# A change to a kernel

A Trainium2 kernel in raw Bass. Each change is traced through the code before it is run; then its result is given, and at the end why.

## The inputs

The reference program's inputs, by name, type and shape:

~~~text
L0_attn_x: float32 [4, 1024, 1024]
L0_attn_wq_w: float32 [1024, 1024]
L0_attn_wq_b: float32 [1024]
L0_attn_wk_w: float32 [1024, 256]
L0_attn_wk_b: float32 [256]
L0_attn_wv_w: float32 [1024, 256]
L0_attn_wv_b: float32 [256]
L0_attn_wo_w: float32 [1024, 1024]
L0_attn_wo_b: float32 [1024]
L0_ffn_router_w: float32 [4, 1024]
L0_ffn_A: float32 [4, 16, 1024]
L0_ffn_B: float32 [4, 1024, 16]
L0_c: float32 [4, 1024]
L0_wmod: float32 [1024, 6144]
~~~

## The kernel

This version passes the check below. Parts that the changes do not touch are left out, as marked.

~~~python
import math
from contextlib import ExitStack
from dataclasses import dataclass
from typing import Any
import concourse.bass as bass
from concourse import mybir
ALU = mybir.AluOpType
ACT = mybir.ActivationFunctionType
F32 = mybir.dt.float32
F32R = mybir.dt.float32r
BF16 = mybir.dt.bfloat16
AX_X = mybir.AxisListType.X
P = 128
EPS = 1e-5
GATE_FLOOR = 0.25
def is_int(i, value):
    return isinstance(i, int) and i == value
# ... lines 18 to 34 left out
    v_out: Any
AHEAD = 22
# ... lines 37 to 42 stand in the diff
    bo: Any
    ga: Any
    mod_rows: Any
    down: Any
    up_w: Any
# ... lines 48 to 53 stand in the diff
    mod_in: Any
    down_in: Any
    up_w_in: Any
    up_in: Any
    up_step: Any
# ... lines 59 to 65 stand in the diff
    S = NTOK // NB
    KT = D // P
    NKV = w_k.shape[1]
    HD = 32
    REP = D // NKV
    G = NKV // HD
    E = 4
    R = lora_out.shape[0] // E
# ... lines 74 to 76 left out
    assert S == 2 * BLK and REP * HD == P and KT == 8 and NBLK == 8 and G == 8
    NIT = NB * G
    q_hi_d = nc.dram_tensor("q_hi_d", (NIT, P, S), F32, kind="Internal").ap()
    q_lo_d = nc.dram_tensor("q_lo_d", (NIT, P, S), F32, kind="Internal").ap()
# ... lines 81 to 87 stand in the diff
        def keep(name, shape, dt):
            return whole.enter_context(nc.sbuf_tensor(name, shape, dt))
        def sem(name):
            return whole.enter_context(nc.semaphore(name))
        ident = keep("ident", [P, P], F32)
        q_at = -(-nc.sbuf_base // 32) * 32
        q_st = keep("q_st", [3 * HD + 2, 4, 2, S], F32R)
        k_at = q_at + 8 * S * 4
        k_st = keep("k_st", [3 * HD + 2, 2, S], F32R)
        two_sum = keep("two_sum", [P, 4, 512], F32)
        m_at = k_at + 2 * S * 4 + 4 * 512 * 4
        m_hi = keep("m_hi", [16, P], F32R)
        m_lo = keep("m_lo", [16, P], F32R)
        assert nc.sbuf_base == m_at + 2 * P * 4
        mx = keep("mx", [P, 2, 16], F32)
        s_ps = whole.enter_context(nc.psum_tensor("s_ps", [P, 2, S], F32))
        ahead = Ahead(q_st, k_st, mx, m_hi, m_lo, s_ps, [sem(f"q_in{u}") for u in range(4)],
                      [sem(f"k_in{u}") for u in range(2)], sem("s_ready"), sem("max_done"), sem("m_turned"),
                      sem("m_hi_done"), sem("m_lo_done"), sem("m_in"),
                      [sem(f"qk_out{s}") for s in range(2)], [sem(f"v_out{s}") for s in range(2)])
        project(nc, x, w_q, w_k, w_v, b_q, b_k, b_v, c_t, w_mod, ident_in, ident,
                q_hi_d, q_lo_d, k_hi_d, k_lo_d, v_d, mod_raw_d, mod_gate_d, ahead, q_at, k_at, m_at)
        wo_hi = keep("wo_hi", [P, KT, D], F32R)
        wo_at = nc.sbuf_base
# ... lines 112 to 122 stand in the diff
                    at("bo", [P, D], F32, p_at + 4 * D * 4), at("ga", [P, NB, D], F32, p_at + 7 * D * 4),
# ... lines 124 to 136 stand in the diff
            def _(sp):
                attention[0](sp)
                ending[0](sp)
            @block.gpsimd
            def _(pool):
                attention[1](pool)
                ending[1](pool)
            @block.scalar
            def _(act):
                attention[2](act)
                ending[2](act)
            @block.vector
            def _(dve):
                attention[3](dve)
                ending[3](dve)
            @block.tensor
            def _(pe):
                attention[4](pe)
                ending[4](pe)
def project(nc, x, w_q, w_k, w_v, b_q, b_k, b_v, c_t, w_mod, ident_in, ident,
            q_hi_d, q_lo_d, k_hi_d, k_lo_d, v_d, mod_raw_d, mod_gate_d, ahead, q_at, k_at, m_at):
    NTOK, D = x.shape
    NB = c_t.shape[2]
    KT = D // P
    NKV = w_k.shape[1]
    KVT = NKV // P
    HD = 32
    G = NKV // HD
# ... lines 165 to 194 left out
    for kt in range(KT):
# ... lines 196 to 203 left out
    RING = [("mod", 0, kt) for kt in range(KT)]
    for kt in range(KT // 2):
# ... lines 206 to 209 left out
    def loaded(item):
        at = RING.index(item)
# ... lines 212 to 236 left out
    with ExitStack() as ctx:
        def sb(name, shape, dt):
            return ctx.enter_context(nc.sbuf_tensor(name, shape, dt))
        def sem(name):
            return ctx.enter_context(nc.semaphore(name))
        def at(name, shape, dt, offset):
            return nc.alloc_sbuf_tensor_at(name, shape, dt, offset=offset)
# ... lines 244 to 283 left out
        x_in = sem("x_in")
# ... lines 285 to 306 left out
        with nc.Block() as block:
            @block.sync
            def _(sp):
                def fetch(half):
                    if not is_int(half, 0):
                        sp.wait_ge(turned, half * KT)
                    sp.dma_start(xn[:, :, :], x[bass.ds(half * HALF, HALF), :].rearrange("(t p) d -> p t d", p=P))\
                      .then_inc(x_in, 16)
                sp.dma_start(cs[:, :, :], c_t).then_inc(small_in, 16)
                sp.dma_start(ident[:, :], ident_in).then_inc(small_in, 16)
                sp.dma_start(bias_qk[:, 0:QG], b_q).then_inc(small_in, 16)
                sp.dma_start(bias_qk[:, QG:QK], b_k).then_inc(small_in, 16)
                sp.dma_start(bias_v[:, :], b_v.partition_broadcast(P)).then_inc(small_in, 16)
                def load(item):
                    at = RING.index(item)
# ... lines 322 to 330 left out
                    if item[0] == "mod":
                        half, kt = item[1:]
                        src = w_mod_t[:, kt, 0:2 * D].rearrange("p (v c n) -> p v c n", v=2, c=2)[:, :, half]
# ... lines 334 to 350 left out
                def do(i, b, par, evs, vec):
                    cols = slice(par * BLK, (par + 1) * BLK)
                    for ev in evs:
# ... lines 354 to 405 left out
                        elif ev == ("mod", 1):
                            sp.wait_ge(row_ready, vec + 1)
                            for j in range(4):
                                src = slice(32 * j, 32 * j + 25, 8)
                                for d, t in ((mod_raw_d, mrow), (mod_gate_d, mgate)):
                                    dst = d.rearrange("v b n -> (v b) n")[bass.ds(vec * NB, NB),
                                                                          j * HALF:(j + 1) * HALF]
                                    sp.dma_start(dst, t[src, :]).then_inc(row_out, 16)
# ... lines 414 to 483 left out
            def _(dve):
# ... lines 485 to 488 left out
                nc.vector.reciprocal(ce[:, :, :], cr[:, :, :]).then_inc(c_step, 1)
                dve.wait_ge(c_step, 2)
                nc.vector.tensor_tensor(cr[:, :, :], cs[:, :, :], ce[:, :, :], ALU.mult).then_inc(c_step, 1)
                dve.wait_ge(c_step, 3)
                nc.vector.tensor_copy(c_rep[:, :, :].rearrange("p k (b r) -> p k b r", b=NB),
                                      cr[:, :, :].unsqueeze(3).broadcast_to([P, KT, NB, 8])).then_inc(c_done, 1)
                def do(i, b, par, evs, vec):
                    for ev in evs:
                        if ev[0] == "stats":
                            half = i * 2 + (2 + ev[1])
                            xs = normed(i, ev[1])
                            if not is_int(i, -1):
                                dve.wait_ge(x_in, half * 16)
                            else:
                                dve.wait_ge(x1_in if ev[1] else x_in, 16)
# ... lines 504 to 512 left out
                        elif ev[0] == "norm":
                            half = i * 2 + (2 + ev[1])
                            dve.wait_ge(std_done, half + 1)
                            nc.vector.reciprocal(rstd[:, :], std[:, :]).then_inc(ln_step, 1)
# ... lines 517 to 541 left out
                        elif ev[0] == "turn":
# ... lines 543 to 548 left out
                            at = b + par
                            nc.vector.tensor_scalar(h_f[:, bank, :], t_ps[:, bank, 0:HALF],
                                                    scale1[:, kt, bass.ds(at, 1)], shift[:, kt, bass.ds(at, 1)],
                                                    ALU.mult, ALU.add).then_inc(h_ready, 1)
# ... lines 553 to 566 left out
                        elif ev[0] == "scores":
# ... lines 568 to 571 left out
                            nc.vector.tensor_reduce(ahead.mx[:, e // 16, e % 16:e % 16 + 1], ahead.s_ps[:, e % 2, :],
                                                    AX_X, ALU.max).then_inc(ahead.max_done, 1)
# ... lines 574 to 595 left out
            def _(pe):
# ... lines 597 to 615 left out
                def do(i, b, par, evs, vec):
                    for ev in evs:
# ... lines 618 to 643 left out
                        elif ev[0] == "scores":
# ... lines 645 to 655 left out
                            for n in range(2):
                                last = nc.tensor.matmul(ahead.s_ps[:, e % 2, n * BLK:(n + 1) * BLK],
                                                        ahead.q_st[0:3 * HD, pair, jj, t * P:(t + 1) * P],
                                                        ahead.k_st[0:3 * HD, 0, n * BLK:(n + 1) * BLK],
                                                        start=True, stop=True)
                            last.then_inc(ahead.s_ready, 1)
                        elif ev[0] == "negate":
                            pe.wait_ge(ahead.max_done, AHEAD - 3)
                            nc.tensor.matmul(ahead.s_ps[0:16, 0, 0:P], ahead.mx[:, 0, :], ident[:, :],
                                             start=True, stop=True).then_inc(ahead.m_turned, 1)
                        elif ev[0] == "group" and is_int(i, 0) and ev[1] < OBANKS:
                            pass
                        elif ev[0] == "group":
# ... lines 669 to 674 left out
                            bank = (par * NG + g) % OBANKS
                            for kt in range(KT):
                                for n, (h, w) in enumerate(((h_hi, w_hi), (h_hi, w_lo), (h_lo, w_hi))):
                                    begin, end = kt == 0 and n == 0, kt == KT - 1 and n == 2
                                    if g < QK:
                                        last = nc.tensor.matmul(o_ps[:, bank, :], w[:, kt, g * P:(g + 1) * P],
                                                                h[par][:, kt, :], start=begin, stop=end)
                                    else:
                                        v = g - QK
                                        last = nc.tensor.matmul(o_ps[:, bank, 0:NKV],
                                                                h[par][:, kt, v * P:(v + 1) * P],
                                                                w[:, kt, D + NKV:NW], start=begin, stop=end)
                            last.then_inc(o_ready, 1)
                        elif ev[0] == "mod":
# ... lines 689 to 699 left out
                                last.then_inc(stage_used, 1)
                stage_base = [loaded(RING[-SLOTS + slot]) for slot in range(SLOTS)]
# ... lines 702 to 708 stand in the diff
    KT = w_o.shape[0] // P
    D = w_o.shape[1]
    SCALE = float(HD) ** -0.5
    QW = 512
    NQW = S // QW
    HEADS = REP // NQW
    NPAIR = NIT * REP // HEADS
    NKT = S // P
    STEPS = NKT
    TILES = STEPS * REP
    STACK = 3 * HD
    ROWS = STACK + 2
    QR = 4
    NS = HEADS * NKT
    ADDED = (0, 1, 2, 5, 6, 7)
    SUMS = len(ADDED) - 1
    LATE = (6, 7)
# ... lines 726 to 733 stand in the diff
    FIRST = [4, 4, 4, 5, 5, 5, 5, 4, 4, 4, 4]
    assert sum(FIRST) == 3 * KT * NQW
    PIECES = KT * NQW
# ... lines 737 to 739 left out
    assert PIECES == NPAIR // QR and D == NQW * QW
    assert KT == NKT and NS == 16 and sorted(ADDED + (TWO, TWO + 1)) == list(range(NKT))
    START_PLAN = [(1, e) for e in range(AHEAD - NS, NS)] + [(2, e) for e in range(NS // 2)]
    START_STEPS = [3, 3, 2, 2, 2, 2, 2, 2]
    assert sum(START_STEPS) == len(START_PLAN)
    STEADY_PLAN = [(1, e) for e in range(NS // 2, NS)] + [(2, e) for e in range(NS // 2)]
    def below(i, value):
        return isinstance(i, int) and i < value
    def beside(pair, slot, s):
        if is_int(pair, 0):
            at = sum(START_STEPS[:s])
            part = START_PLAN[at:at + START_STEPS[s]]
# ... lines 752 to 755 left out
    def sb(name, shape, dt):
        return ctx.enter_context(nc.sbuf_tensor(name, shape, dt))
    def sem(name):
        return ctx.enter_context(nc.semaphore(name))
    q_st, k_st, mx, m_hi, m_lo, s_ps = ahead.q_st, ahead.k_st, ahead.mx, ahead.m_hi, ahead.m_lo, ahead.s_ps
# ... lines 761 to 774 stand in the diff
    m_turned, m_hi_done, m_lo_done, m_in = ahead.m_turned, ahead.m_hi_done, ahead.m_lo_done, ahead.m_in
# ... lines 776 to 784 left out
    sum_used = sem("sum_used")
    two_done = sem("two_done")
    joined = sem("joined")
    waited_pool = sem("waited_pool")
# ... lines 789 to 797 stand in the diff
        with eng.Fori(1, NPAIR // QR - 1) as n:
            for slot in range(QR):
                do(n * QR + slot, slot, n * 2 + slot // 2, n)
        for pair in range(NPAIR - QR, NPAIR):
            do(pair, pair % QR, pair // 2, PIECES - 1)
    def columns(w, n):
        return w.rearrange("p k (h c) -> p (k h) c", c=QW)[:, bass.ds(n, 1), :].rearrange("p o c -> p (o c)")
    def sync(sp):
        def load_q(pair, slot):
            for row, src in ((0, q_hi_d), (1, q_lo_d), (2, q_hi_d)):
                sp.dma_start(q_st[row * HD:(row + 1) * HD, slot, :, :].bitcast(F32),
                             src.rearrange("i (j d) s -> (i j) d s", d=HD)[bass.ds(pair * HEADS, HEADS)]
                             .rearrange("j d s -> d j s")).then_inc(q_in[slot], 16)
        def load_k(it, u):
            for row, src in ((0, k_hi_d), (1, k_hi_d), (2, k_lo_d)):
                sp.dma_start(k_st[row * HD:(row + 1) * HD, u, :].bitcast(F32), src[bass.ds(it * HD, HD), :])\
                  .then_inc(k_in[u], 16)
        def load_v(it, u):
            sp.dma_start(v_sb[:, u, :, :], v_d.rearrange("i p t c -> (i p) t c")[bass.ds(it * P, P)])\
              .then_inc(v_in[u], 16)
        def put_max(pair, slot):
            sp.wait_ge(m_lo_done, pair + 1)
            for n, part in enumerate((m_hi, m_lo)):
                sp.dma_start(q_st[STACK + n:STACK + n + 1, slot, :, :].bitcast(F32)
# ... lines 822 to 835 stand in the diff
            sp.wait_ge(ahead.v_out[s], 16 * 32 // 2)
        def do(pair, slot, it, group):
            u = slot // 2
            if not below(pair, 1):
                sp.wait_ge(st_ready, pair * TILES)
            if slot % 2 == 0 and not is_int(it, NIT - 1):
                load_k(it + 1, 1 - u)
            if below(pair, NPAIR - QR + 1) or not isinstance(pair, int):
                load_q(pair + (QR - 1), (slot + QR - 1) % QR)
            if slot % 2 == 1 and not is_int(it, NIT - 1):
                if not below(pair, 2):
                    sp.wait_ge(num_done, (pair - 1) * STEPS)
                load_v(it + 1, 1 - u)
            if is_int(pair, 0):
# ... lines 850 to 858 stand in the diff
                    sp.dma_start(meet.mod_rows[:, v, :], mod_raw_d[1 + v].rearrange("b (k p) -> (b k) p", p=P))\
# ... lines 860 to 867 stand in the diff
                sp.wait_ge(meet.a_lo_done, 1)
                for T in range(2, 4):
# ... lines 870 to 875 stand in the diff
                    sp.dma_start(meet.x_sb[:, T, :], x[T * P:(T + 1) * P, :]).then_inc(meet.x_in[T], 16)
                sp.wait_ge(sum_done, pair * SUMS + 2)
# ... lines 878 to 884 stand in the diff
                    sp.dma_start(meet.up_w[n * P // 2:(n + 1) * P // 2, :], lora_out).then_inc(meet.up_w_in, 16)
# ... lines 886 to 895 stand in the diff
            pool.wait_ge(sum_done, pair * SUMS + SUMS)
            pool.wait_ge(two_done, pair * REP + REP)
            pool.sem_inc(waited_pool, 1)
            nc.gpsimd.dma_start(p_sum[:, par, :, :].rearrange("p c q -> p (c q)"),
                                two_sum[:, :, :].rearrange("p c q -> p (c q)"), accum_op=ALU.add)\
              .then_inc(joined, 16)
        def do(pair, slot, it, group):
            if not below(pair, 1):
                join(pair - 1, (slot - 1) % 2)
            total = p_sum[:, slot % 2, :, :]
            for n, kt in enumerate(ADDED[1:]):
                if is_int(pair, NPAIR - 1) and kt in LATE:
                    continue
                pool.wait_ge(exp_done, pair * TILES + (kt * REP + REP))
                if n == 0:
                    if not below(pair, 2):
                        pool.wait_ge(sum_used, pair - 1)
                    before = p_t[:, ADDED[0], :, :]
                else:
# ... lines 915 to 932 stand in the diff
        nc.gpsimd.tensor_tensor(meet.up_f[:, :], meet.up_hi[:, 0, :].bitcast(F32), meet.up_w[:, :], ALU.mult)\
# ... lines 934 to 947 stand in the diff
            if not is_int(pair, 0):
                act.wait_ge(m_in, pair * 32)
            nc.scalar.activation(m_hi[:, :], m_ps, ACT.Copy, scale=-1.0).then_inc(m_hi_done, 1)
# ... lines 951 to 957 stand in the diff
                if not below(pair, 1):
                    act.wait_ge(num_done, (pair - 1) * STEPS + (s + 1))
                    if s in ADDED:
                        act.wait_ge(sum_done, (pair - 1) * SUMS + max(ADDED.index(s), 1))
                    else:
                        act.wait_ge(two_done, (pair - 1) * REP + REP)
# ... lines 964 to 969 left out
                for c in range(REP):
                    act.wait_ge(st_ready, pair * TILES + (s * REP + c + 1))
                    nc.scalar.activation(p_t[:, s, c, :], st_ps[:, c % 2, :], ACT.Exp, scale=SCALE)\
                      .then_inc(exp_done, 1)
                    if c == 1 and s == 0 and not below(pair, 1):
# ... lines 975 to 979 left out
    def vector(dve):
        def maximum(pair, slot, e):
            if e == 0 and not below(pair, 2):
                dve.wait_ge(m_turned, pair - 1)
            dve.wait_ge(s_ready, pair * NS + (e + 1))
            nc.vector.tensor_reduce(mx[:, slot % 2, e:e + 1], s_ps[:, e % 2, :], AX_X, ALU.max)\
              .then_inc(max_done, 1)
        def max_lo(pair):
# ... lines 988 to 990 left out
            nc.vector.scalar_tensor_tensor(m_lo[:, :], m_ps, -1.0, m_hi[:, :].bitcast(F32), ALU.mult,
                                           ALU.subtract).then_inc(m_lo_done, 1)
        def add_two(pair, c):
            dve.wait_ge(exp_done, pair * TILES + ((TWO + 1) * REP + c + 1))
            if c == 0 and not below(pair, 1):
# ... lines 996 to 1017 stand in the diff
              .then_inc(wo_lo_done, 1)
        def tile_lo(T):
            dve.wait_ge(meet.a_hi_done, T + 1)
            nc.vector.tensor_tensor(meet.a_lo[T][:, :, :], meet.a_f[:, T, :, :], meet.a_hi[T][:, :, :].bitcast(F32),
                                    ALU.subtract).then_inc(meet.a_lo_done, 1)
        def do(pair, slot, it, group):
            for s in range(STEPS):
                if s == TURN_STEP + 1 and not is_int(pair, NPAIR - 1):
                    max_lo(pair + 1)
                if s == 0 and not below(pair, 1):
# ... lines 1028 to 1035 stand in the diff
                    split(group)
                if is_int(pair, NPAIR - 2) and s == FIRST_STEP - 2:
                    tile_lo(0)
                if is_int(pair, NPAIR - 1) and s == LOW_STEP:
# ... lines 1040 to 1048 stand in the diff
            if e == 0 and n == 0:
                pe.wait_ge(q_in[slot], (pair - slot) * (48 // QR) + 48)
# ... lines 1051 to 1055 left out
            part = nc.tensor.matmul(s_ps[:, e % 2, n * QW:(n + 1) * QW],
                                    q_st[0:STACK, slot, jj, t * P:(t + 1) * P],
                                    k_st[0:STACK, slot // 2, n * QW:(n + 1) * QW],
                                    start=True, stop=True)
            if n == NQW - 1:
                part.then_inc(s_ready, 1)
        def turn_max(pair, slot):
# ... lines 1063 to 1065 left out
            elif not below(pair, 3):
                pe.wait_ge(den_taken, pair - 2)
            nc.tensor.matmul(m_ps, mx[:, slot % 2, :], ident[:, :], start=True, stop=True)\
              .then_inc(m_turned, 1)
        def scores(pair, slot, s, c):
            h, jj = c // HEADS, c % HEADS
            if not (below(pair, 1) and s == 0 and c < 2):
                pe.wait_ge(exp_done, pair * TILES + (s * REP + c - 1))
            if s == 0 and c == 0:
                pe.wait_ge(m_in, pair * 32 + 32)
            nc.tensor.matmul(st_ps[:, c % 2, :], k_st[:, slot // 2, s * P:(s + 1) * P],
                             q_st[:, slot, jj, h * QW:(h + 1) * QW], start=True, stop=True)\
              .then_inc(st_ready, 1)
        def add_num(pair, slot, s):
            pe.wait_ge(exp_done, pair * TILES + (s * REP + REP))
            if s == 0:
                if slot % 2 == 0:
                    pe.wait_ge(v_in[slot // 2], (pair - slot) * (16 // QR) + 16)
                if not below(pair, 1):
                    pe.wait_ge(num_taken, pair)
            for c in range(REP):
                last = nc.tensor.matmul(num_ps[c * HD:(c + 1) * HD, :], v_sb[:, slot // 2, s, :],
                                        p_t[:, s, c, :], start=s == 0, stop=s == NKT - 1)
            last.then_inc(num_done, 1)
        def add_sum(pair, par):
            last = is_int(pair, NPAIR - 1)
            if last:
                pe.wait_ge(sum_done, pair * SUMS + SUMS - len(LATE))
                pe.wait_ge(den_taken, NPAIR - 1)
            else:
                pe.wait_ge(joined, pair * 16 + 16)
                if is_int(pair, NPAIR - 2):
                    pe.wait_ge(den_taken, NPAIR - 2)
# ... lines 1099 to 1103 left out
            done.then_inc(sum_used, 1)
        def add_two(pair):
            pe.wait_ge(two_done, pair * REP + REP)
# ... lines 1107 to 1113 left out
            done.then_inc(two_used, 1)
        def after(pair, slot, s):
            return (pair, slot, s + 1) if s < STEPS - 1 else (pair + 1, (slot + 1) % QR, 0)
        def first_tile(begin, end):
# ... lines 1118 to 1121 left out
            terms = ((meet.a_hi[0], wo_hi), (meet.a_hi[0], wo_lo), (meet.a_lo[0], wo_hi))
            for m in range(begin, end):
                half, k, n = m // (3 * KT), m // 3 % KT, m % 3
                cols = slice(half * QW, (half + 1) * QW)
# ... lines 1126 to 1130 left out
        def do(pair, slot, it, group):
            for s in range(STEPS):
                before = (pair, slot, s - 1) if s else (pair - 1, (slot - 1) % QR, STEPS - 1)
                if not (below(pair, 1) and s == 0):
                    add_num(*before)
                if s == SUM_STEP and not below(pair, 1):
# ... lines 1137 to 1141 left out
                halves = [(item, n) for item in beside(pair, slot, s) for n in range(NQW)]
# ... lines 1143 to 1163 left out
        pairs(pe, do)
        add_num(NPAIR - 1, QR - 1, STEPS - 1)
# ... lines 1166 to 1177 stand in the diff
    NT = NTOK // P
    TPB = NT // NB
    HW = 512
    XR = 4
    def at(name, shape, dt, offset):
        return nc.alloc_sbuf_tensor_at(name, shape, dt, offset=offset)
    small_at = [q_at + 7 * D * 4]
    def small(name, shape, dt):
        begin = small_at[0]
        small_at[0] = begin + -(-4 * math.prod(shape[1:]) // 32) * 32
        assert small_at[0] <= q_at + 8 * D * 4
# ... lines 1189 to 1195 stand in the diff
    h_t = at("h_t", [P, 2, KT, P], F32, p_at + 20 * D * 4)
    xn = at("xn2", [P, D], F32, q_at + 6 * D * 4)
# ... lines 1198 to 1219 left out
    t_ps = back_ps[:, 0:2, :].rearrange("p u n -> p (u n)")
    g_ps = back_ps[:, 2, :]
    d_ps = back_ps[:, 3, :]
    MID_T = slice(P, 2 * P)
    bo_in = meet.bo_in
    mod_in = meet.mod_in
    ga_in = meet.ga_in
    down_in, up_in, up_step = meet.down_in, meet.up_in, meet.up_step
    earlier_loaded = sem("earlier_loaded")
# ... lines 1229 to 1235 stand in the diff
    o_taken = sem("o2_taken")
# ... lines 1237 to 1270 left out
    def batch(table, b):
        return table[:, bass.ds(b, 1), :].rearrange("p b n -> p (b n)")
    def sync(sp):
        for u in range(XR):
            sp.sem_inc(y_out[u], 16)
        def tables(slot):
            if slot == 1:
                sp.dma_start(earlier[:, :, :], earlier_in).then_inc(earlier_loaded, 16)
                for b in range(1, NB):
                    sp.dma_start(up_hi[:, b, :].bitcast(F32), mod_gate_d[3, b, :].partition_broadcast(2 * ER))\
                      .then_inc(up_in[1], 16)
                for b in range(2, NB):
# ... lines 1283 to 1296 stand in the diff
                tables(slot)
            old = tile_of(slot, b, t, LAG + 1)
            if old:
                store(old)
        def store(old):
            T, _, t = old
            sp.wait_ge(y_ready, T * 2 + 2)
            sp.dma_start(out[bass.ds(T * P, P), :], x1[:, t % XR, :]).then_inc(y_out[t % XR], 16)
        slots(sp, both)
        store((NT - 1, NB - 1, TPB - 1))
        for u in range(XR):
            sp.wait_ge(y_out[u], 16 * NT // XR + 16)
    def gpsimd(pool):
        def do(slot, b, t):
            now = tile_of(slot, b, t, 0)
# ... lines 1312 to 1317 stand in the diff
            if is_int(slot, 2):
                pool.wait_ge(a_lo_done, 3)
                nc.gpsimd.memset(up_lo[ER:2 * ER, :, :].bitcast(F32), 0.0).then_inc(up_step, 1)
                pool.wait_ge(up_step, 4)
                up_low(0)
            if isinstance(slot, int) and 3 <= slot < 2 + NB:
# ... lines 1324 to 1326 left out
                nc.gpsimd.tensor_tensor(up_f[:, :], up_hi[:, bb, :].bitcast(F32), up_w[:, :], ALU.mult)\
# ... lines 1328 to 1337 left out
    def scalar(act):
        def do(slot, b, t):
            now = tile_of(slot, b, t, 0)
# ... lines 1341 to 1347 stand in the diff
            if now:
# ... lines 1349 to 1357 left out
            if now:
# ... lines 1359 to 1365 stand in the diff
                                                ACT.Identity, bias=batch(shift2, bb)[:, kt:kt + 1],
# ... lines 1367 to 1377 left out
    def vector(dve):
        nc.vector.memset(eps[:, :], EPS).then_inc(consts, 1)
        dve.wait_ge(bo_in, 16)
# ... lines 1381 to 1385 left out
        def do(slot, b, t):
            now = tile_of(slot, b, t, 2)
            if now:
# ... lines 1389 to 1395 left out
                nc.vector.tensor_tensor(xs, o_ps[:, tt % 2, :], bo[:, :], ALU.add).then_inc(o_taken, 1)
                dve.wait_ge(o_taken, T + 1)
                nc.vector.tensor_tensor(xs, xs, batch(ga, bb), ALU.mult).then_inc(ln_step, 1)
                dve.wait_ge(ln_step, T * 3 + 1)
                dve.wait_ge(x_in[tt % 4], (T - tt % 4) * 4 + 16)
                nc.vector.tensor_tensor(xs, xs, x_sb[:, tt % 4, :], ALU.add).then_inc(x1_ready, 1)
# ... lines 1402 to 1409 left out
                nc.vector.reciprocal(rstd[:, :], std[:, :]).then_inc(ln_step, 1)
# ... lines 1411 to 1426 left out
            if mids:
                T = mids[0]
                at = [0]
                if is_int(T, 0):
                    dve.wait_ge(earlier_loaded, 16)
                def step(ins):
                    at[0] += 1
                    ins.then_inc(r_step, 1)
                    dve.wait_ge(r_step, T * STEPS + at[0])
# ... lines 1436 to 1588 left out
~~~

## The check

Each version is built for the chip and then run in the instruction-level simulator with its race detector on. The run must end, and the outputs must be finite and agree with the reference within bounds. A version can fail by a data race, a semaphore race, a deadlock, NaN or inf, wrong values, a read of memory that it has not written, or a refusal by the build. The simulator fills memory that was never written with NaN and refuses most reads of bytes that still belong to an earlier tile. The race detector takes semaphore waits and drains, with what follows from them, as order. Queue order serves between TensorE's matmuls and transposes, except in the row-tile case below; on another engine it does not order a compute instruction's write after an earlier compute instruction's read, whatever the distance. It also counts as data races, when nothing orders them, two engines on one PSUM bank and 32-partition quadrant, reads included; two matmuls from different row tiles of one tiling mode into one bank and quadrant; and two Pool instructions in which different Q7 cores both read or both write the same 16 partitions, the cores being counted from each operand's start partition. A wait on an engine's compute instruction covers its earlier compute instructions. Most reads of SBUF or PSUM bytes last written under another tensor's name are refused, padding included.

## Change 1, to the kernel above

~~~diff
--- before.py
+++ after.py
@@ -37,6 +37,7 @@
 @dataclass
 class Meet:
     a_f: Any
+    r_f: Any
     a_hi: Any
     a_lo: Any
     x_sb: Any
@@ -48,6 +49,8 @@
     up_f: Any
     up_hi: Any
     a_in: Any
+    r_in: Any
+    a_div_done: Any
     x_in: Any
     bo_in: Any
     ga_in: Any
@@ -59,7 +62,7 @@
     a_hi_done: Any
     a_lo_done: Any
     o_ready: Any
-    a_ready: Any
+    rden_out: Any
 def adaln_block(nc, x, w_q, w_k, w_v, w_o, b_q, b_k, b_v, b_o, lora_in, lora_out, c_t, w_mod, ident_in, earlier_in, out):
     NTOK, D = x.shape
     NB = c_t.shape[2]
@@ -81,7 +84,9 @@
     k_hi_d = nc.dram_tensor("k_hi_d", (NIT * HD, S), F32, kind="Internal").ap()
     k_lo_d = nc.dram_tensor("k_lo_d", (NIT * HD, S), F32, kind="Internal").ap()
     v_d = nc.dram_tensor("v_d", (NIT, P, S // P, HD), F32, kind="Internal").ap()
-    att_d = nc.dram_tensor("att_d", (NIT, P, S), F32, kind="Internal").ap()
+    num_d = nc.dram_tensor("num_d", (NIT, P, S), F32, kind="Internal").ap()
+    den_d = nc.dram_tensor("den_d", (NIT * REP, S), F32, kind="Internal").ap()
+    rden_d = nc.dram_tensor("rden_d", (NIT * REP, S), F32, kind="Internal").ap()
     mod_raw_d = nc.dram_tensor("mod_raw_d", (4, NB, D), F32, kind="Internal").ap()
     mod_gate_d = nc.dram_tensor("mod_gate_d", (4, NB, D), F32, kind="Internal").ap()
     with ExitStack() as whole:
@@ -112,11 +117,12 @@
         wo_lo = keep("wo_lo", [P, KT, D], F32R)
         assert nc.sbuf_base == wo_at + KT * D * 4
         wo_f = nc.alloc_sbuf_tensor_at("wo_f", [P, KT, D], F32, offset=wo_at)
+        r_f = keep("r_f", [P, KT, P], F32)
         p_at = nc.sbuf_base
         back_ps = whole.enter_context(nc.psum_tensor("back_ps", [P, 4, 512], F32))
         def at(name, shape, dt, offset):
             return nc.alloc_sbuf_tensor_at(name, shape, dt, offset=offset)
-        meet = Meet(at("a_f", [P, 2, KT, P], F32, q_at),
+        meet = Meet(at("a_f", [P, 2, KT, P], F32, q_at), r_f,
                     [at(f"a_hi{u}", [P, KT, P], F32R, q_at + (2 + 2 * u) * S * 4) for u in range(2)],
                     [at(f"a_lo{u}", [P, KT, P], F32R, q_at + (3 + 2 * u) * S * 4) for u in range(2)],
                     at("x_sb", [P, 4, D], F32, p_at),
@@ -124,13 +130,14 @@
                     at("mod_rows", [NB * KT, 2, P], F32, p_at + 22 * D * 4), at("down", [P, KT, P], F32, p_at + 5 * D * 4),
                     at("up_w", [P, D], F32, p_at + 6 * D * 4), at("up_f", [P, D], F32, p_at + 11 * D * 4),
                     at("up_hi", [P, NB, D], F32R, k_at),
-                    [sem(f"a_in{u}") for u in range(2)], [sem(f"x_in{u}") for u in range(4)], sem("bo_in"),
+                    [sem(f"a_in{u}") for u in range(2)], sem("r_in"), sem("a_div_done"),
+                    [sem(f"x_in{u}") for u in range(4)], sem("bo_in"),
                     [sem(f"ga_in{u}") for u in range(2)], sem("mod_in"), sem("down_in"), sem("up_w_in"),
                     [sem(f"up_in{u}") for u in range(2)], sem("up_step"), sem("a_hi_done"), sem("a_lo_done"),
-                    sem("o2_ready"), sem("a_ready"))
+                    sem("o2_ready"), sem("rden_out"))
         attention = attend(nc, whole, x, w_o, b_o, lora_in, lora_out, mod_raw_d, mod_gate_d, ident, wo_hi, wo_lo, wo_f,
-                           q_hi_d, q_lo_d, k_hi_d, k_lo_d, v_d, att_d, ahead, two_sum, back_ps, meet, p_at)
-        ending = finish(nc, whole, x, earlier_in, ident, wo_hi, wo_lo, att_d,
+                           q_hi_d, q_lo_d, k_hi_d, k_lo_d, v_d, num_d, den_d, rden_d, ahead, two_sum, back_ps, meet, p_at)
+        ending = finish(nc, whole, x, earlier_in, ident, wo_hi, wo_lo, num_d, rden_d,
                         mod_gate_d, out, s_ps, back_ps, meet, q_at, k_at, p_at)
         with nc.Block() as block:
             @block.sync
@@ -702,7 +709,7 @@
                 do(-1, -1, 1, FIRST, None)
                 blocks(pe, do)
 def attend(nc, ctx, x, w_o, b_o, lora_in, lora_out, mod_raw_d, mod_gate_d, ident, wo_hi, wo_lo, wo_f,
-           q_hi_d, q_lo_d, k_hi_d, k_lo_d, v_d, att_d, ahead, two_sum, back_ps, meet, p_at):
+           q_hi_d, q_lo_d, k_hi_d, k_lo_d, v_d, num_d, den_d, rden_d, ahead, two_sum, back_ps, meet, p_at):
     NIT, _, S = q_hi_d.shape
     HD = 32
     REP = P // HD
@@ -726,8 +733,9 @@
     TWO = 3
     TWO_STEPS = (5, 6, 7)
     SUM_STEP = 7
-    DIVIDE_STEPS = (1, 2, 3)
     DIVIDE_AFTER = 2
+    DEN_STEP = 1
+    RDEN_STEP = 4
     TURN_STEP = 5
     LORA_SCALE = 4.0
     FIRST_STEP = STEPS - 3
@@ -761,14 +769,12 @@
     p_t = sb("p_t", [P, NKT, REP, QW], F32)
     p_sum = sb("p_sum", [P, 2, REP, QW], F32)
     num_sb = sb("num_sb", [P, 2, QW], F32)
-    den_t = sb("den_t", [P, QW // 32, 32], F32)
-    rden = sb("rden", [P, QW], F32)
+    den_sb = sb("den_sb", [P, 2, QW], F32)
     assert nc.sbuf_base == p_at + 4 * (NKT + 2) * REP * QW + 4 * 4 * QW
     v_sb = sb("v_sb", [P, 2, NKT, HD], F32)
     assert nc.sbuf_base == p_at + 4 * 22 * D + 4 * 2 * NKT * HD
     ones = sb("ones", [P, HD], F32)
-    rden_c = sb("rden_c", [P, QW // 32], F32)
-    a_sb = sb("a_sb", [P, 2, QW], F32)
+    rden = sb("rden", [P, REP * QW // P], F32)
     st_ps, num_ps, den_ps = back_ps[:, 0:2, :], back_ps[:, 2, :], back_ps[:, 3, :]
     m_ps = den_ps[0:NS, 0:P]
     q_in, k_in, s_ready, max_done = ahead.q_in, ahead.k_in, ahead.s_ready, ahead.max_done
@@ -789,9 +795,11 @@
     two_used = sem("two_used")
     num_taken = sem("num_taken")
     den_taken = sem("den_taken")
-    rden_step = sem("rden_step")
-    a_ready = meet.a_ready
-    a_out = [sem(f"a_out{u}") for u in range(2)]
+    num_out = [sem(f"num_out{u}") for u in range(2)]
+    den_out = [sem(f"den_out{u}") for u in range(2)]
+    den_back = sem("den_back")
+    rden_done = sem("rden_done")
+    rden_out = meet.rden_out
     def pairs(eng, do):
         for pair in range(QR):
             do(pair, pair, pair // 2, 0)
@@ -822,14 +830,34 @@
                              .rearrange("o j s -> o (j s)"), part[:, :].bitcast(F32))\
                   .then_inc(m_in, 16)
         def store(pair, par):
-            sp.wait_ge(a_ready, pair + 1)
+            sp.wait_ge(num_taken, pair + 1)
             for h in range(NQW):
-                sp.dma_start(att_d.rearrange("i p s -> (i p) s")[bass.ds(pair * (HEADS * HD), HEADS * HD),
+                sp.dma_start(num_d.rearrange("i p s -> (i p) s")[bass.ds(pair * (HEADS * HD), HEADS * HD),
                                                                  h * QW:(h + 1) * QW],
-                             a_sb[h * HEADS * HD:(h + 1) * HEADS * HD, par, :]).then_inc(a_out[par], 16)
+                             num_sb[h * HEADS * HD:(h + 1) * HEADS * HD, par, :]).then_inc(num_out[par], 16)
+            for h in range(NQW):
+                if h == 0:
+                    sp.wait_ge(den_taken, pair + 1)
+                elif not below(pair, 2):
+                    sp.wait_ge(rden_out, pair * 16 - 16)
+                sp.dma_start(den_d[bass.ds(pair * HEADS, HEADS), h * QW:(h + 1) * QW],
+                             den_sb[h * HEADS * HD:(h + 1) * HEADS * HD:HD, par, :]).then_inc(den_out[par], 16)
+        def spread(d, pair):
+            return d[bass.ds(pair * HEADS, HEADS)].rearrange("j (n c) -> (j n) c", c=REP * QW // P)
+        def load_den(pair, par):
+            sp.wait_ge(den_out[par], (pair - par) * (8 * NQW) + 16 * NQW)
+            sp.dma_start(rden[:, :], spread(den_d, pair)).then_inc(den_back, 16)
+        def store_rden(pair):
+            sp.wait_ge(rden_done, pair + 1)
+            sp.dma_start(spread(rden_d, pair), rden[:, :]).then_inc(rden_out, 16)
         def load_a(T):
-            src = att_d.rearrange("i p s -> (i p) s")[0:KT * P, T * P:(T + 1) * P]
+            src = num_d.rearrange("i p s -> (i p) s")[0:KT * P, T * P:(T + 1) * P]
             sp.dma_start(meet.a_f[:, T % 2, :, :], src.rearrange("(k p) s -> p k s", p=P)).then_inc(meet.a_in[T % 2], 16)
+        def load_r(T):
+            for j in range(REP):
+                sp.dma_start(meet.r_f[j * HD:(j + 1) * HD, :, :],
+                             rden_d[0:KT * REP, T * P:(T + 1) * P].rearrange("(k j) s -> j k s", j=REP)[j]
+                             .partition_broadcast(HD)).then_inc(meet.r_in, 16)
         load_v(0, 0)
         for s in range(2):
             sp.wait_ge(ahead.qk_out[s], 32 * 80 // 2)
@@ -850,9 +878,11 @@
                 sp.dma_start(wo_f[:, :, :], w_o.rearrange("(k p) n -> p k n", p=P)).then_inc(wo_in, 16)
             if is_int(pair, NPAIR - 3):
                 for par in range(2):
-                    sp.wait_ge(a_out[par], 16 * NQW * NPAIR // 8)
+                    sp.wait_ge(num_out[par], 16 * NQW * NPAIR // 8)
+                sp.wait_ge(rden_out, 16 * NPAIR // 4)
                 for T in range(2):
                     load_a(T)
+                load_r(0)
             if is_int(pair, NPAIR - 2):
                 sp.wait_ge(num_done, pair * STEPS)
                 for v in range(2):
@@ -860,8 +890,15 @@
                       .then_inc(meet.mod_in, 16)
                 sp.dma_start(meet.up_hi[:, 0, :].bitcast(F32), mod_gate_d[3, 0, :].partition_broadcast(P))\
                   .then_inc(meet.up_in[0], 16)
-            if not (below(pair, 2) or is_int(pair, NPAIR - 1)):
+            if not below(pair, 4):
+                store_rden(pair - 4)
+            if not below(pair, 2):
                 store(pair - 2, slot % 2)
+            if not below(pair, 3):
+                load_den(pair - 3, 1 - slot % 2)
+            if is_int(pair, NPAIR - 2):
+                sp.wait_ge(meet.a_div_done, 1)
+                load_r(1)
             if not is_int(pair, NPAIR - 1):
                 put_max(pair + 1, (slot + 1) % QR)
             else:
@@ -870,6 +907,8 @@
                     if T == 3:
                         sp.wait_ge(meet.a_lo_done, 2)
                     load_a(T)
+                sp.wait_ge(meet.a_div_done, 2)
+                load_r(2)
                 sp.wait_ge(sum_done, pair * SUMS + 1)
                 sp.wait_ge(num_done, pair * STEPS + 2)
                 for T in range(4):
@@ -878,7 +917,6 @@
                 sp.wait_ge(num_done, pair * STEPS + 3)
                 sp.dma_start(meet.bo[:, :], b_o[0, :].partition_broadcast(P)).then_inc(meet.bo_in, 16)
                 sp.dma_start(meet.down[:, :, :], lora_in).then_inc(meet.down_in, 16)
-                store(pair - 2, slot % 2)
                 sp.wait_ge(two_done, NPAIR * REP)
                 sp.wait_ge(num_done, pair * STEPS + 5)
                 for n in range(2):
@@ -886,10 +924,18 @@
                 for b in range(2):
                     sp.dma_start(meet.ga[:, b, :], mod_gate_d[0, b, :].partition_broadcast(P)).then_inc(meet.ga_in[b], 16)
         pairs(sp, do)
-        store(NPAIR - 2, NPAIR % 2)
-        store(NPAIR - 1, (NPAIR - 1) % 2)
+        for pair in (NPAIR - 2, NPAIR - 1):
+            store_rden(pair - 2)
+            store(pair, pair % 2)
+            load_den(pair - 1, 1 - pair % 2)
+        store_rden(NPAIR - 2)
+        sp.wait_ge(rden_out, 16 * NPAIR - 16)
+        load_den(NPAIR - 1, (NPAIR - 1) % 2)
+        store_rden(NPAIR - 1)
         for u in range(2):
-            sp.wait_ge(a_out[u], 16 * NQW * NPAIR // 2)
+            sp.wait_ge(num_out[u], 16 * NQW * NPAIR // 2)
+            sp.wait_ge(den_out[u], 16 * NQW * NPAIR // 2)
+        sp.wait_ge(rden_out, 16 * NPAIR)
     def gpsimd(pool):
         nc.gpsimd.memset(ones[:, :], 1.0).then_inc(consts, 1)
         def join(pair, par):
@@ -915,18 +961,19 @@
                     pool.wait_ge(sum_done, pair * SUMS + n)
                     before = total
                 nc.gpsimd.tensor_tensor(total, before, p_t[:, kt, :, :], ALU.add).then_inc(sum_done, 1)
-                if kt == DIVIDE_AFTER and not below(pair, 2):
-                    divide(pair - 2, slot % 2)
-        def divide(pair, par):
-            pool.wait_ge(rden_step, pair * 2 + 2)
-            pool.wait_ge(num_taken, pair + 1)
-            if not below(pair, 2):
-                pool.wait_ge(a_out[par], (pair - par) * (8 * NQW))
-            nc.gpsimd.tensor_tensor(a_sb[:, par, :], rden[:, :], num_sb[:, par, :], ALU.mult).then_inc(a_ready, 1)
+                if kt == DIVIDE_AFTER:
+                    if is_int(pair, NPAIR - 3):
+                        divide_tile(0)
+                    if is_int(pair, NPAIR - 2):
+                        divide_tile(1)
+        def divide_tile(T):
+            pool.wait_ge(meet.a_in[T], 16)
+            pool.wait_ge(meet.r_in, 16 * REP * (T + 1))
+            nc.gpsimd.tensor_tensor(meet.a_f[:, T, :, :], meet.a_f[:, T, :, :], meet.r_f[:, :, :], ALU.mult)\
+              .then_inc(meet.a_div_done, 1)
         pairs(pool, do)
         pool.wait_ge(meet.up_w_in, 32)
         nc.gpsimd.tensor_scalar(meet.up_w[:, :], meet.up_w[:, :], LORA_SCALE, None, ALU.mult).then_inc(meet.up_step, 1)
-        divide(NPAIR - 2, NPAIR % 2)
         pool.wait_ge(meet.up_step, 1)
         pool.wait_ge(meet.up_in[0], 16)
         pool.wait_ge(num_done, (NPAIR - 1) * STEPS + 6)
@@ -934,14 +981,13 @@
           .then_inc(meet.up_step, 1)
         pool.wait_ge(meet.up_step, 2)
         nc.gpsimd.tensor_copy(meet.up_hi[:, 0, :], meet.up_f[:, :]).then_inc(meet.up_step, 1)
-        divide(NPAIR - 1, (NPAIR - 1) % 2)
     def scalar(act):
         def split(n):
             if is_int(n, 0):
                 act.wait_ge(wo_in, 16)
             nc.scalar.copy(columns(wo_hi, n), columns(wo_f, n)).then_inc(wo_hi_done, 1)
         def tile_hi(T):
-            act.wait_ge(meet.a_in[T], 16)
+            act.wait_ge(meet.a_div_done, T + 1)
             nc.scalar.copy(meet.a_hi[T][:, :, :], meet.a_f[:, T, :, :]).then_inc(meet.a_hi_done, 1)
         def max_hi(pair):
             act.wait_ge(m_turned, pair + 1)
@@ -951,7 +997,7 @@
         def take_num(pair, par):
             act.wait_ge(num_done, pair * STEPS + STEPS)
             if not below(pair, 2):
-                act.wait_ge(a_ready, pair - 1)
+                act.wait_ge(num_out[par], (pair - par) * (8 * NQW))
             nc.scalar.copy(num_sb[:, par, :], num_ps[:, :]).then_inc(num_taken, 1)
         def do(pair, slot, it, group):
             for s in range(STEPS):
@@ -996,22 +1042,16 @@
                 dve.wait_ge(joined, pair * 16)
             nc.vector.tensor_reduce(two_sum[:, c, :], p_t[:, TWO:TWO + 2, c, :].rearrange("p s q -> p q s"),
                                     AX_X, ALU.add).then_inc(two_done, 1)
-        def divide(pair, piece):
-            if piece == 0:
-                dve.wait_ge(sum_used, pair + 1)
-                if is_int(pair, NPAIR - 1):
-                    dve.wait_ge(two_used, 1)
-                nc.vector.transpose(den_t[:, :, :].rearrange("p c r -> p (c r)"), den_ps[:, :])\
-                  .then_inc(den_taken, 1)
-            elif piece == 1:
-                dve.wait_ge(den_taken, pair + 1)
-                nc.vector.reciprocal(rden_c[:, :], den_t[:, :, 0]).then_inc(rden_step, 1)
-            else:
-                dve.wait_ge(rden_step, pair * 2 + 1)
-                if not below(pair, 1):
-                    dve.wait_ge(a_ready, pair)
-                nc.vector.transpose(rden[:, :], rden_c[:, :].unsqueeze(2).broadcast_to([P, QW // 32, 32]))\
-                  .then_inc(rden_step, 1)
+        def take_den(pair, par):
+            dve.wait_ge(sum_used, pair + 1)
+            if is_int(pair, NPAIR - 1):
+                dve.wait_ge(two_used, 1)
+            if not below(pair, 2):
+                dve.wait_ge(den_out[par], (pair - par) * (8 * NQW))
+            nc.vector.tensor_reduce(den_sb[:, par, :], den_ps.unsqueeze(2), AX_X, ALU.max).then_inc(den_taken, 1)
+        def invert(pair):
+            dve.wait_ge(den_back, pair * 16 + 16)
+            nc.vector.reciprocal(rden[:, :], rden[:, :]).then_inc(rden_done, 1)
         def split(n):
             dve.wait_ge(wo_hi_done, n + 1)
             nc.vector.tensor_tensor(columns(wo_lo, n), columns(wo_f, n), columns(wo_hi, n).bitcast(F32), ALU.subtract)\
@@ -1028,8 +1068,10 @@
                     add_two(pair - 1, REP - 1)
                 if s in TWO_STEPS:
                     add_two(pair, TWO_STEPS.index(s))
-                if s in DIVIDE_STEPS and not below(pair, 2):
-                    divide(pair - 2, DIVIDE_STEPS.index(s))
+                if s == DEN_STEP and not below(pair, 2):
+                    take_den(pair - 2, slot % 2)
+                if s == RDEN_STEP and not below(pair, 3):
+                    invert(pair - 3)
                 for item in beside(pair, slot, s):
                     maximum(*item)
                 if slot == SPLIT_SLOT and s == LOW_STEP:
@@ -1040,9 +1082,11 @@
                     tile_lo(1)
         pairs(dve, do)
         add_two(NPAIR - 1, REP - 1)
+        take_den(NPAIR - 2, NPAIR % 2)
+        invert(NPAIR - 3)
+        take_den(NPAIR - 1, (NPAIR - 1) % 2)
         for pair in (NPAIR - 2, NPAIR - 1):
-            for piece in range(3):
-                divide(pair, piece)
+            invert(pair)
     def tensor(pe):
         pe.wait_ge(consts, 1)
         def entry(pair, slot, e, n):
@@ -1166,12 +1210,14 @@
         add_sum(NPAIR - 1, (NPAIR - 1) % 2)
         add_two(NPAIR - 1)
     return sync, gpsimd, scalar, vector, tensor
-def finish(nc, ctx, x, earlier_in, ident, wo_hi, wo_lo, att_d, mod_gate_d, out,
+def finish(nc, ctx, x, earlier_in, ident, wo_hi, wo_lo, num_d, rden_d, mod_gate_d, out,
            s_ps, back_ps, meet, q_at, k_at, p_at):
     NTOK, D = x.shape
     KT = D // P
     NB = mod_gate_d.shape[1]
-    G = att_d.shape[0] // NB
+    G = num_d.shape[0] // NB
+    HD = 32
+    REP = P // HD
     E = 4
     ER = meet.up_w.shape[0] // 2
     R = ER // E
@@ -1189,7 +1235,7 @@
         return at(name, shape, dt, begin)
     def sem(name):
         return ctx.enter_context(nc.semaphore(name))
-    a_f, a_hi, a_lo, x_sb, bo, ga = meet.a_f, meet.a_hi, meet.a_lo, meet.x_sb, meet.bo, meet.ga
+    a_f, r_f, a_hi, a_lo, x_sb, bo, ga = meet.a_f, meet.r_f, meet.a_hi, meet.a_lo, meet.x_sb, meet.bo, meet.ga
     mod_rows, down, up_w, up_f, up_hi = meet.mod_rows, meet.down, meet.up_w, meet.up_f, meet.up_hi
     up_lo = at("up_lo", [2 * ER, NB, D], F32R, p_at + 12 * D * 4)
     x1 = at("x1", [P, XR, D], F32, p_at + 16 * D * 4)
@@ -1229,7 +1275,7 @@
     mod_ready = sem("mod_ready")
     consts = sem("consts2")
     mod_turned = sem("mod_turned")
-    a_in, x_in = meet.a_in, meet.x_in
+    a_in, r_in, a_div_done, x_in = meet.a_in, meet.r_in, meet.a_div_done, meet.x_in
     a_hi_done = meet.a_hi_done
     a_lo_done = meet.a_lo_done
     o_ready = meet.o_ready
@@ -1283,14 +1329,22 @@
                     sp.dma_start(ga[:, b, :], mod_gate_d[0, b, :].partition_broadcast(P)).then_inc(ga_in[1], 16)
         def do(slot, b, t):
             now = tile_of(slot, b, t, 0)
+            if is_int(slot, 3):
+                load_r(3, 0, 3)
             if now and not (isinstance(now[0], int) and now[0] < 4):
                 T, b, t = now
                 u = t % 2
                 sp.wait_ge(a_lo_done, T - 1)
-                src = att_d.rearrange("i p s -> (i p) s")[bass.ds(b * (G * P), G * P), t * P:(t + 1) * P]
+                src = num_d.rearrange("i p s -> (i p) s")[bass.ds(b * (G * P), G * P), t * P:(t + 1) * P]
                 sp.dma_start(a_f[:, u, :, :], src.rearrange("(k p) s -> p k s", p=P)).then_inc(a_in[u], 16)
+                load_r(T, b, t)
                 sp.wait_ge(x1_ready, T - 3)
                 sp.dma_start(x_sb[:, t % 4, :], x[bass.ds(T * P, P), :]).then_inc(x_in[t % 4], 16)
+        def load_r(T, b, t):
+            sp.wait_ge(a_div_done, T)
+            src = rden_d[bass.ds(b * (G * REP), G * REP), t * P:(t + 1) * P].rearrange("(k j) s -> j k s", j=REP)
+            for j in range(REP):
+                sp.dma_start(r_f[j * HD:(j + 1) * HD, :, :], src[j].partition_broadcast(HD)).then_inc(r_in, 16)
         def both(slot, b, t):
             do(slot, b, t)
             if isinstance(slot, int):
@@ -1312,6 +1366,9 @@
             if now and not (isinstance(now[0], int) and now[0] < 2):
                 T, b, t = now
                 u = t % 2
+                pool.wait_ge(a_in[u], (T - u) * 8 + 16)
+                pool.wait_ge(r_in, T * (16 * REP) + 16 * REP)
+                nc.gpsimd.tensor_tensor(a_f[:, u, :, :], a_f[:, u, :, :], r_f[:, :, :], ALU.mult).then_inc(a_div_done, 1)
                 pool.wait_ge(a_hi_done, T + 1)
                 nc.gpsimd.tensor_tensor(a_lo[u][:, :, :], a_f[:, u, :, :], a_hi[u][:, :, :].bitcast(F32),
                                         ALU.subtract).then_inc(a_lo_done, 1)
@@ -1341,7 +1398,7 @@
             if now and not (isinstance(now[0], int) and now[0] < 2):
                 T, _, tt = now
                 u = tt % 2
-                act.wait_ge(a_in[u], (T - u) * 8 + 16)
+                act.wait_ge(a_div_done, T + 1)
                 act.wait_ge(o_ready, T * 2 - 2)
                 nc.scalar.copy(a_hi[u][:, :, :], a_f[:, u, :, :]).then_inc(a_hi_done, 1)
             now = tile_of(slot, b, t, 2)
@@ -1359,7 +1416,7 @@
                 T, bb, tt = now
                 act.wait_ge(mod_ready, 1)
                 if is_int(T, 0):
-                    act.wait_ge(meet.a_ready, att_d.shape[0] * 2)
+                    act.wait_ge(meet.rden_out, 16 * num_d.shape[0] * 2)
                 act.wait_ge(turned, T + 1)
                 for kt in range(KT):
                     last = nc.scalar.activation(h_t[:, tt % 2, kt, :], t_ps[:, kt * P:(kt + 1) * P],
~~~

### Trace

1. Hunks in order.
 - `Meet` gains `r_f`, `r_in`, `a_div_done`; `a_ready` becomes `rden_out`.
 - DRAM `att_d` becomes `num_d`, `den_d`, `rden_d`.
 - `r_f` [P, KT, P] is kept before `p_at`.
 - In `attend`, `den_t`, old `rden`, `rden_c`, `a_sb` go; `den_sb` [P,2,512] and `rden` [128,16] come.
 - SP: new `store`, `load_den`, `store_rden`, `load_r`, and a new order at the last pairs and tail.
 - Pool: `divide` becomes `divide_tile`. ACT: `tile_hi` and `take_num` waits change. DVE: `take_den` and `invert` replace `divide`.
 - `finish`: `load_r` per tile, a Pool multiply on `a_f`, ACT waits on `a_div_done`, and the first `h_t` write waits on `rden_out`.

2. Space and asserts. `r_f` adds 8*128*4 = 4096 bytes. Added: 4096 + `den_sb` 4096 + `rden` 64 = 8256. Removed: 2048 + 2048 + 64 + 4096 = 8256. Net zero. The assert after `den_sb` wants 4*4*QW bytes; `num_sb` and `den_sb` each give 2*QW floats. It holds, as does the `v_sb` one.

3. Shapes. S = 1024, QW = 512, HEADS = 2. `den_sb[h*64:(h+1)*64:32]` is two rows, matching `den_d[bass.ds(pair*2, 2), h*512...]`. `spread` cuts 2 rows of 1024 into 128 rows of 16, which fits `rden`. Row i*4+j of `rden_d` holds head j of instance i; `r_f[j*32:(j+1)*32, k, :]` takes row k*4+j; `num_d` partition p = j*32+d lands in `a_f[p, k]`. The indices agree. The strided partitions appear only in dim 0 of a DMA. The reduce over `den_ps.unsqueeze(2)` has length 1, so max copies the value; one PSUM input on VectorE is legal. Pool touches only SBUF in `divide_tile`.

4. Is `rden` overwritten while `store_rden` still reads it? SP in pair 4: `store_rden(0)`, `store(2)` with `sp.wait_ge(rden_out, 16)`, then `load_den(1)`. At pair p, `store(p-2)` waits `(p-3)*16`, exactly the p-3 stores through pair p-4. In the tail, `store(62)` waits 976 = 61*16 before `load_den(61)`; `store(63)` waits 992 before `load_den(62)`; the explicit wait at `16*NPAIR-16` guards `load_den(63)`. `invert` waits `den_back`, and `store_rden` waits `rden_done`. One transfer per semaphore is in flight, so the full count is meaningful, which matters because the Trainium skill's DMA page warns of two DMAs sharing one semaphore. Closed.

5. `den_sb` and `num_sb` reuse. `take_den(2)` waits `den_out[0] >= 32`, both halves of pair 0; `take_den(63)` waits 62*16 = 992 = 31 stores of 32. `take_num` uses the same count on `num_out`. The next store on that parity needs the later `num_taken` or `den_taken`, so no early increment fills a count.

6. Does the steady loop deadlock? SP in pair p needs `rden_done` p-3 (`invert(p-4)`, DVE pair p-1), `num_taken` p-1 (ACT early in pair p-1), and `den_taken` p-1 (DVE step 1 of pair p). Then `load_den(p-3)` is issued, and DVE reaches `invert(p-3)` at step 4. Only then come `max_lo` at step 6 and `put_max`. `take_den(p-2)` needs `sum_used` p-1 from PE step 7 of pair p-1. No cycle. `turn_max(p+1)` at step 5 needs `den_taken` p-1, given at step 1.

7. Last pairs, with NPAIR = 16*NB; at NB = 4 it is 64. Batch 0 is pairs 0 to 15: `num_out` needs 8*32 = 256 = 4*64, `rden_out` 16*16 = 256. Both waits have that value. Pool in pair 61 after kt = 2 waits `a_in[0]` and `r_in` 64, issued at SP's head of pair 61. SP pair 62 waits `a_div_done` 1, loads r(1), then `put_max(63)`. Pool pair 62 waits `r_in` 128, which depends on `take_den(60)` at DVE step 1 and on nothing later of Pool. `a_hi[0]` and `a_hi[1]` lie in q slots 1 and 2, so their copies belong in pairs 62 and 63, after the divides can finish. The call lines are left out.

8. SP pair 63: `store_rden(59)`, `store(61)`, `load_den(60)`, then loads of tiles 2 and 3 behind `a_lo_done` 1 and 2, then r(2) behind `a_div_done` 2. DVE has `take_den(61)` at step 1 and `invert(60)` at step 4, both served earlier. Tail: DVE runs `take_den(62)`, `invert(61)`, `take_den(63)`, `invert(62)`, `invert(63)`; SP runs store(62), load_den(61), store_rden(61), store(63), load_den(62), matching step by step. PE's last `add_sum` needs `den_taken` 63, given by `take_den(62)` before `take_den(63)` needs `sum_used` 64.

9. Removed Pool divides. Does Pool write `up_f` (over p_t[5]) without order after its own add reading p_t[5]? `pool.wait_ge(meet.up_step, 1)` waits on a later Pool instruction, which covers the adds. SP's old end wait also covered all sums; now `den_out` comes from `take_den(63)`, after `sum_used` 64 and `two_used`, and PE waited the last sums. Closed.

10. `h_t` at p_at+20*D*4 covers `num_sb` and `den_sb`. ACT waits `rden_out >= 1024`. That implies SP's waits in `load_den(62)` and `load_den(63)`, hence all `den_out`. SP waits `num_out` of pairs 62 and 63 only after issuing `store_rden(63)`. Can `h_t` be written while the `num_sb` store reads? SP's `finish` starts with `sp.sem_inc(y_out[u], 16)`, after those waits. Its evident reader is the DVE write of `x1` (final count `16*NT//XR+16` includes it); a path to ACT would run through x1, the turn, and `turned`. The DVE wait itself is left out. If the h_t stage lags three slots, another path exists: r(3) is issued by SP after its end waits, then Pool, then `a_div_done` 4 on ACT. No printed line shows an open path.

11. PSUM banks at the join: `rden_out` 1024 implies `den_taken` 64 and `num_taken` 64 through SP, so the g and d matmuls after `h_t` follow both reads.

12. `finish`. T = 2: Pool waits `a_in[0]` 32 and `r_in` 192, both from the attention SP code. T = 3: slot 3 `load_r(3,0,3)` waits `a_div_done` 3, then Pool `r_in` 256. T = 4: `a_f[0]` is reloaded after `a_lo_done` 3, `r_f` after `a_div_done` 4. The last, T = 31, waits `r_in` 2048 = 32*64. Pool's read of `a_f` for `a_lo` waits `a_hi_done`, which follows ACT's `a_div_done` wait, so in-place write and read are ordered. SP's wait on Pool's previous multiply needs only earlier tiles; no cycle.

13. Weighing. Counts, indices, space and slot order agree. The riskiest new access is the `h_t` write over `num_sb`; `sp.sem_inc(y_out[u], 16)` behind SP's `num_out` waits may close it, with the reader unseen. A data race there is the leading alternative; the forecast is a pass.

Verdict before the run: it passes the check (chance of passing: 77 in 100).

### Result

The version failed with a data race.

~~~text
RaceCondition: Single-core race (core 0)
WRITE(up_lo_4563) without proper synchronization with prior op READ(p_t) which is PE instruction #9657, but this WRITE is only synchronized with PE instructions through #9648.
Prior Instruction I-12414 :  PE Matmult out=[dt.float32@back_ps_set+1536:[[2048, 32], [1, 512]]] in=[dt.float32@p_t_set+12288:[[16384, 128], [1, 512]], dt.float32@ones_set:[[32, 128], [1, 32]]] start_tensor_calc=False stop_tensor_calc=False tile_size=(128, 32) tile_position=(0, 0) 
Current Instruction I-5918 :  PL Memset wait:S[a_lo_done]>=3 out=[dt.float32@up_lo_4563_set+262144:[[4096, 64], [1, 4096]]] mode=Const constant=0  update:S[up_step]++1
~~~

## Trying a fix

The earlier read is PE's #9657: a matmul into `back_ps` element 1536, the `den_ps` bank, from `p_t` element 12288, which is `p_t[:, 6, 0, :]`. With the message's offsets and `LATE`, it is likely in the last `add_sum`. The write is Pool's slot-2 memset of `up_lo`, at `p_at + 12 * D * 4`, over `p_t[6]` and `p_t[7]`. Its `a_lo_done` wait reaches PE only through #9648. The removed `divide(NPAIR - 1, ...)` waited `rden_step` 128, behind DVE's `sum_used` 64. Step 9 checked only `up_f`, not this write, which lost that order. Pool needs an order after the last `add_sum`; `sum_used` is local to `attend`, so the wait goes where that divide stood and covers every later Pool write to `up_lo`. No other printed write shows the slip.

~~~diff
--- before.py
+++ after.py
@@ -982,4 +982,5 @@
         pool.wait_ge(meet.up_step, 2)
         nc.gpsimd.tensor_copy(meet.up_hi[:, 0, :], meet.up_f[:, :]).then_inc(meet.up_step, 1)
+        pool.wait_ge(sum_used, NPAIR)
     def scalar(act):
         def split(n):
~~~

`add_sum` increments `sum_used` once a pair, so `NPAIR` covers the late matmuls and the PE work before them. The last `add_sum` needs Pool's finished adds and `den_taken` 63, which needs `join(62)` from Pool's last pair and stores issued earlier by SP; none needs Pool's ending, so no cycle appears. No space changes. The remaining risk is a hidden second fault, chiefly `h_t` over `num_sb`. A pass is favoured. Chance of passing: 78 in 100.

The patched version failed with a data race.

~~~text
RaceCondition: Single-core race (core 0)
WRITE(up_lo_4563) without proper synchronization with prior op READ(p_t) which is PE instruction #9657, but this WRITE is only synchronized with PE instructions through #9652.
Prior Instruction I-12415 :  PE Matmult out=[dt.float32@back_ps_set+1536:[[2048, 32], [1, 512]]] in=[dt.float32@p_t_set+12288:[[16384, 128], [1, 512]], dt.float32@ones_set:[[32, 128], [1, 32]]] start_tensor_calc=False stop_tensor_calc=False tile_size=(128, 32) tile_position=(0, 0) 
Current Instruction I-5919 :  PL Memset wait:S[a_lo_done]>=3 out=[dt.float32@up_lo_4563_set+262144:[[4096, 64], [1, 4096]]] mode=Const constant=0  update:S[up_step]++1
~~~

### A second try, on top of the first

The first try fell short: its cause named the right reader and memset, but the wrong increment. The same pair of accesses remains; only the reach of Pool's waits moved, from PE #9648 to #9652. So the last `add_sum`'s `done` is likely #9652, four matmuls after #9648, one for each of `REP`. The read of `p_t[:, 6, 0, :]` in #9657 comes after it. PE's printed tail runs `add_sum` and then `add_two(NPAIR - 1)`, so the `LATE` matmuls likely stand there, behind four on `two_sum`. `add_two` ends in `done.then_inc(two_used, 1)`. `take_den` waits both `sum_used` and `two_used` 1 for the last pair, as the removed divide chain did. Pool has to wait `two_used` 1, which covers PE's earlier instructions as well; the `sum_used` wait is then superfluous.

~~~diff
--- before.py
+++ after.py
@@ -982,5 +982,5 @@
         pool.wait_ge(meet.up_step, 2)
         nc.gpsimd.tensor_copy(meet.up_hi[:, 0, :], meet.up_f[:, :]).then_inc(meet.up_step, 1)
-        pool.wait_ge(sum_used, NPAIR)
+        pool.wait_ge(two_used, 1)
     def scalar(act):
         def split(n):
~~~

`two_used` 1 comes from PE's final `add_two`, so #9657 and its neighbours precede the memset. `add_two` needs `two_done` at `NPAIR * REP`, which DVE gives before `take_den(NPAIR - 2)`, and nothing from Pool's ending, so no cycle appears. DVE already waits this count for the last pair, which suggests one increment in all. The risk left is the unseen place of `done` and a hidden second fault such as `h_t` over `num_sb`; a pass is favoured. Chance of passing: 84 in 100.

The patched version passed the check.

The run confirms that `two_used` 1 orders the memset behind the racing read; it was simulated, not run on a chip. It cures the fault. That `done` in `add_two` follows the `LATE` matmuls rested on left-out lines, as did the first try's "likely in the last `add_sum`", which its run refuted. Placed in `attend`, the wait also holds Pool's tile 2 multiply; with `two_used` shared, it could stand before the memset.

## Why change 1 failed

A memset over reused SBUF needs a wait that covers the last reader on the other engine; a count that PE raises earlier in its queue does not serve. The rule comes from the check: semaphore waits and drains, with what follows from them, are order, and a wait on an engine's compute instruction covers its earlier compute instructions.

The runs place the unordered read after the increment of the last `add_sum` and no later than that of `add_two(NPAIR - 1)`. What protected the memset before the change was therefore the `two_used` half of DVE's wait. The removed `divide(NPAIR - 1, ...)` brought it to Pool through `rden_step`, because DVE's old piece 0 waited `two_used` 1 for the last pair before it raised `den_taken`.

The Trainium skill's architecture overview calls unsynchronised access to one memory a real hazard: on a chip the memset could zero terms of the last denominators. How often it would win is not run.

The trace in hindsight. Step 9 went wrong. It treated the removed divides as a question about `up_f` over `p_t[5]`, then closed with "now `den_out` comes from `take_den(63)`, after `sum_used` 64 and `two_used`". That order holds for SP; before the memset, Pool no longer waited on anything behind it. The step even named the semaphore that Pool lacked. Its remark that PE waited the last sums is true, but closes nothing for kts 6 and 7, which are not in the last pair's `SUMS - len(LATE)` = 3 sums and which PE reads directly.

Step 12 followed Pool's multiply and `a_lo` in `finish` but never visited `nc.gpsimd.memset(up_lo[ER:2 * ER, :, :]...)`. The chain `a_lo_done` 3, `a_hi_done` 3, `o_ready` 2, and the `num_done` 512 of ACT's `take_num(63)`, all stop before the tail `add_sum`, and so before `add_two`. The lines that call `take_num(63)` and raise `o_ready` 2 are left out; the first message's #9648 agrees with this.

Step 10's path through `y_out` rested on an unseen reader. The runs report no fault there, and the patched version leaves it unchanged. Step 13 therefore named the wrong access as the riskiest.

To carry over. When a wait-bearing block is removed from an engine, list the later accesses of that engine that relied on it, writes into reused SBUF above all, and check that each is still ordered after the conflicting accesses on other engines, including operands one engine skips and another reads directly. Where the last conflicting access is a compute instruction's, the order may come directly or through a chain of waits, but it has to start at a count raised by that instruction or by a later compute instruction of its engine, or at or behind a later drain of that engine, not at one raised earlier in the same queue.
